# A change to a kernel

A Trainium2 kernel in Tile. Each change is traced through the code before it is run; then its result is given, and at the end why.

## The inputs

The reference program's inputs, by name, type and shape:

~~~text
L0_attn_hidden_states: float32 [2, 512, 512]
L0_attn_Wq: float32 [512, 4096]
L0_attn_bq: float32 [4096]
L0_attn_Wk: float32 [512, 4096]
L0_attn_bk: float32 [4096]
L0_attn_Wv: float32 [512, 4096]
L0_attn_bv: float32 [4096]
L0_attn_Wo: float32 [4096, 512]
L0_attn_bo: float32 [512]
L0_attn_gq: float32 [4096]
L0_attn_gk: float32 [4096]
L0_ffn_W_base: float32 [512, 512]
L0_ffn_b_base: float32 [512]
L0_ffn_W_gate: float32 [8, 512]
L0_ffn_W_thr: float32 [1, 512]
L0_ffn_b_thr: float32 [1]
L0_ffn_A: float32 [8, 16, 512]
L0_ffn_B: float32 [8, 512, 16]
~~~

## The kernel

This version passes the check below.

~~~python
from contextlib import ExitStack
import concourse.bass as bass
import concourse.tile as tile
from concourse import mybir
from concourse.bass import ts
from concourse.bass_isa import ReduceOp
from concourse.masks import make_identity
from concourse._compat import with_exitstack
F32 = mybir.dt.float32
AF = mybir.ActivationFunctionType
ALU = mybir.AluOpType
AX = mybir.AxisListType
P = 128
S = 512
D = 512
H = 32
INNER = H * P
NT = S // P
NK = D // P
GH = 4
E, R = 8, 16
ET = mybir.EngineType
IN_ORDER = {ET.PE, ET.DVE, ET.Activation, ET.Pool}
LN_EPS = 1e-5
RMS_EPS = 1e-6
@with_exitstack
def kernel_body(ctx: ExitStack, tc: tile.TileContext, x, wq, wk, wv, wo, vecs, rows, wbase, gates, bexp, out):
    nc = tc.nc
    B = x.shape[0]
    N = H * B
    const = ctx.enter_context(tc.tile_pool(name="const", bufs=1))
    xpool = ctx.enter_context(tc.tile_pool(name="xpool", bufs=B * NT))
    npool = ctx.enter_context(tc.tile_pool(name="npool", bufs=B * NK))
    vpool = ctx.enter_context(tc.tile_pool(name="vpool", bufs=2 * B * NT))
    qpool = ctx.enter_context(tc.tile_pool(name="qpool", bufs=5))
    kpool = ctx.enter_context(tc.tile_pool(name="kpool", bufs=5))
    opool = ctx.enter_context(tc.tile_pool(name="opool", bufs=GH * B + 10))
    spool = ctx.enter_context(tc.tile_pool(name="spool", bufs=3))
    tmp = ctx.enter_context(tc.tile_pool(name="tmp", bufs=6))
    wpool = ctx.enter_context(tc.tile_pool(name="wpool", bufs=4))
    small = ctx.enter_context(tc.tile_pool(name="small", bufs=4))
    psum = ctx.enter_context(tc.tile_pool(name="psum", bufs=4, space=bass.MemoryType.PSUM))
    dram = ctx.enter_context(tc.tile_pool(name="dram", bufs=1, space=bass.MemoryType.DRAM))
    def tt(name):
        return tmp.tile([P, 512], F32, tag="tmp", name=name)
    def wide(name):
        return spool.tile([P, NT, 512], F32, tag="wide", name=name)
    turn_of = [0]
    def pt(name, tag=None):
        if tag is None:
            tag = ("ps", "aux")[turn_of[0] % 2]
            turn_of[0] += 1
        return psum.tile([P, 512], F32, tag=tag, name=name)
    def load_x(b, t, name):
        xt = xpool.tile([P, D], F32, tag="x", name=f"{name}{b}_{t}")
        nc.sync.dma_start(out=xt, in_=x[b, ts(t, P), :])
        return xt
    def load_w(src, name):
        w = wpool.tile([P, 4, 512], F32, tag="w", name=name)
        nc.sync.dma_start(out=w, in_=src.rearrange("(c p) f -> p c f", p=P))
        return w
    xs = [[load_x(b, t, "x") for t in range(NT)] for b in range(B)]
    wq0 = load_w(wq[:, ts(0, GH * P)], "w_q0")
    ident = const.tile([P, P], F32, tag="ident", name="ident")
    make_identity(nc, ident)
    ones = const.tile([P, P], F32, tag="ones", name="ones")
    nc.gpsimd.memset(ones, 1.0)
    epst = const.tile([P, 3], F32, tag="epst", name="epst")
    nc.gpsimd.memset(epst[:, 0:1], LN_EPS)
    nc.gpsimd.memset(epst[:, 1:2], RMS_EPS)
    nc.gpsimd.memset(epst[:, 2:3], P * RMS_EPS)
    vec = const.tile([P, 5, H], F32, tag="vec", name="vec")
    nc.sync.dma_start(out=vec, in_=vecs)
    bq, bk, bv = (vec[:, i, :] for i in range(3))
    row = const.tile([P, 2 * D + 1], F32, tag="row", name="row")
    nc.sync.dma_start(out=row, in_=rows.partition_broadcast(P))
    bo_b, bbase_b, bthr = row[:, 0:D], row[:, D : 2 * D], row[:, 2 * D : 2 * D + 1]
    nbthr = const.tile([P, 1], F32, tag="nbthr", name="nbthr")
    gate_sb = const.tile([P, NK, E * R + E + 1], F32, tag="gate", name="gate_sb")
    nc.sync.dma_start(out=gate_sb, in_=gates.rearrange("(c p) f -> p c f", p=P))
    bexp_sb = const.tile([P, D], F32, tag="bexp", name="bexp_sb")
    nc.sync.dma_start(out=bexp_sb, in_=bexp)
    def norms(srcs, name):
        waiting = []
        def ready():
            i, mv, rs = waiting.pop(0)
            nc.vector.reciprocal(rs, rs)
            shift = small.tile([P, 1], F32, tag="shift", name=f"shift_{name}_{i}")
            nc.vector.scalar_tensor_tensor(shift, mv[:, 0:1], -1.0, rs, ALU.mult, ALU.mult)
            return i, rs, shift
        for i, src in enumerate(srcs):
            st = small.tile([P, 6], F32, tag="st", name=f"st_{name}_{i}")
            mv = small.tile([P, 2], F32, tag="mv", name=f"mv_{name}_{i}")
            nc.vector.bn_stats(st, src)
            nc.vector.bn_aggr(mv, st)
            rs = small.tile([P, 1], F32, tag="rs", name=f"rs_{name}_{i}")
            nc.scalar.activation(rs, mv[:, 1:2], AF.Sqrt, bias=epst[:, 0:1], scale=1.0)
            waiting.append((i, mv, rs))
            if i > 0:
                yield ready()
        yield ready()
    def norm_transposed(tiles, name, tag):
        n = wide(f"n_{name}")
        pss = [pt(f"nt_{name}_{c}", tag) for c in range(NK)]
        for i, rs, shift in norms(tiles, name):
            nc.scalar.activation(n[:, i, :], tiles[i], AF.Identity, bias=shift, scale=rs)
            for c in range(NK):
                nc.tensor.transpose(pss[c][:, ts(i, P)], n[:, i, ts(c, P)], ident)
        outs = []
        for c in range(NK):
            o = npool.tile([P, 512], F32, tag="nT", name=f"nT_{name}_{c}")
            if c % 2 == 0:
                nc.vector.tensor_copy(o, pss[c])
            else:
                nc.scalar.copy(o, pss[c])
            outs.append(o)
        return outs
    def project(xTs, w_src, bias, name, pool, keep, accs, first=None):
        for g in range(H // GH):
            w = first if g == 0 and first is not None else load_w(w_src[:, ts(g, GH * P)], f"w_{name}{g}")
            turns = [(j, b) for j in range(GH) for b in range(B)]
            if first is not None and g == 0:
                turns.sort(key=lambda turn: turn[1])
            for j, b in turns:
                h = g * GH + j
                if b == len(xTs):
                    xTs.append(norm_transposed(xs[b], f"a{b}", "aux"))
                ps = pt(f"ps_{name}{b}_{h}")
                for c in range(NK):
                    nc.tensor.matmul(ps, w[:, c, ts(j, P)], xTs[b][c], start=(c == 0), stop=(c == NK - 1))
                o = pool.tile([P, 512], F32, tag=name, name=f"{name}{b}_{h}")
                nc.vector.tensor_scalar(o, ps, bias[:, h : h + 1], None, ALU.add)
                nc.sync.dma_start(out=keep[b, h], in_=o)
                if h == 0:
                    nc.scalar.activation(accs[b], o, AF.Square)
                else:
                    sq = tt(f"sq_{name}{b}_{h}")
                    nc.scalar.activation(sq, o, AF.Square)
                    nc.gpsimd.tensor_tensor(accs[b], accs[b], sq, ALU.add)
                yield h, b
    def attention():
        xTs = [norm_transposed(xs[0], "a0", "aux")]
        nc.vector.tensor_scalar(nbthr, bthr, -1.0, None, ALU.mult)
        gqk = const.tile([P, H], F32, tag="gqk", name="gqk")
        nc.vector.tensor_tensor(gqk, vec[:, 3, :], vec[:, 4, :], ALU.mult)
        same = const.tile([P, 4, 32], F32, tag="same", name="same")
        for i in range(4):
            rows32 = slice(32 * i, 32 * i + 32)
            for j in range(4):
                nc.vector.tensor_copy(same[rows32, j, :], ident[rows32, rows32])
        rqs = [const.tile([P, 512], F32, tag=f"rq{b}", name=f"rq{b}") for b in range(B)]
        rks = [const.tile([P, NT], F32, tag=f"rk{b}", name=f"rk{b}") for b in range(B)]
        keptq = dram.tile([B, H, P, 512], F32, tag="q", name="keptq")
        keptk = dram.tile([B, H, P, 512], F32, tag="k", name="keptk")
        accq = [xpool.tile([P, 512], F32, tag="x", name=f"accq{b}") for b in range(B)]
        acck = [xpool.tile([P, 512], F32, tag="x", name=f"acck{b}") for b in range(B)]
        for _ in project(xTs, wq, bq, "q", qpool, keptq, accq, wq0):
            pass
        for turn in project(xTs, wk, bk, "k", kpool, keptk, acck):
            if turn == (1, 0):
                for b in range(B):
                    ssq = pt(f"ssq{b}")
                    nc.tensor.matmul(ssq, ones, accq[b], start=True, stop=True)
                    nc.scalar.activation(rqs[b], ssq, AF.Sqrt, bias=epst[:, 1:2], scale=1.0 / INNER)
                    nc.vector.reciprocal(rqs[b], rqs[b])
        def key_scales(b):
            ssk = pt(f"ssk{b}")
            for t in range(NT):
                nc.tensor.matmul(ssk[:, t : t + 1], acck[b][:, ts(t, P)], ones[:, 0:1], start=True, stop=True)
            nc.scalar.activation(rks[b], ssk[:, 0:NT], AF.Sqrt, bias=epst[:, 2:3], scale=float(P) / INNER)
            nc.vector.reciprocal(rks[b], rks[b])
        vs, wvs, wos = {}, {}, {}
        def load_wv(g):
            if g < H // GH:
                wvs[g] = load_w(wv[:, ts(g, GH * P)], f"wv{g}")
        def load_wo(g):
            wos[g] = load_w(wo[ts(g, GH * P), :], f"wo{g}")
        def values(g, n):
            b, t = divmod(n, NT)
            ps = pt(f"psv{b}_{g}_{t}")
            for c in range(NK):
                nc.tensor.matmul(ps, xTs[b][c][:, ts(t, P)], wvs[g][:, c, :], start=(c == 0), stop=(c == NK - 1))
            v = vpool.tile([P, 512], F32, tag="v", name=f"v{b}_{g}_{t}")
            nc.scalar.copy(v, ps)
            vs[b, g, t] = v
        qs, kk = {}, {}
        def fetch(i):
            h, b = divmod(i, B)
            k = kpool.tile([P, 512], F32, tag="k", name=f"kh{b}_{h}")
            nc.sync.dma_start(out=k, in_=keptk[b, h])
            q = qpool.tile([P, 512], F32, tag="q", name=f"qh{b}_{h}")
            nc.sync.dma_start(out=q, in_=keptq[b, h])
            qs[i], kk[i] = q, k
        def scaled(i):
            h, b = divmod(i, B)
            nc.vector.scalar_tensor_tensor(qs[i], qs[i], gqk[:, h : h + 1], rqs[b], ALU.mult, ALU.mult)
        ss, ms = {}, {}
        def scores(i):
            h, b = divmod(i, B)
            s = wide(f"s{b}_{h}")
            for k in range(NT):
                ps = pt(f"pss{b}_{h}_{k}")
                nc.tensor.matmul(ps, kk[i][:, ts(k, P)], qs[i], start=True, stop=True)
                nc.scalar.activation(s[:, k, :], ps, AF.Copy, scale=rks[b][:, k : k + 1])
            m = tt(f"m{b}_{h}")
            nc.vector.tensor_tensor(m, s[:, 0, :], s[:, 1, :], ALU.max)
            nc.vector.tensor_tensor(m, m, s[:, 2, :], ALU.max)
            nc.vector.tensor_tensor(m, m, s[:, 3, :], ALU.max)
            top = tt(f"top{b}_{h}")
            nc.gpsimd.partition_all_reduce(top, m, P, ReduceOp.max)
            ss[i], ms[i] = s, top
        def sums(i):
            s = ss[i]
            d = tt(f"d{i}")
            nc.vector.tensor_tensor(d, s[:, 0, :], s[:, 1, :], ALU.add)
            nc.vector.tensor_tensor(d, d, s[:, 2, :], ALU.add)
            nc.vector.tensor_tensor(d, d, s[:, 3, :], ALU.add)
            return d
        def turned(i, d):
            dT = tt(f"dT{i}")
            nc.vector.transpose(dT, d)
            part = small.tile([P, 16], F32, tag="part", name=f"part{i}")
            nc.vector.tensor_reduce(part, dT.rearrange("p (j r) -> p j r", r=32), AX.X, ALU.add)
            return part
        def reciprocals(i, part):
            psd = pt(f"psd{i}")
            nc.tensor.matmul(psd[:, 0:16], same.rearrange("p i c -> p (i c)"), part, start=True, stop=True)
            inv = small.tile([P, 16], F32, tag="inv", name=f"inv{i}")
            nc.vector.reciprocal(inv, psd[:, 0:16])
            r = tt(f"r{i}")
            nc.vector.transpose(
                r.rearrange("p (j c) -> p j c", c=32), inv.unsqueeze(2).to_broadcast([P, 16, 32])
            )
            return r
        def exponentials(i):
            s, top = ss[i], ms[i]
            nc.vector.tensor_tensor(s, s, top.unsqueeze(1).to_broadcast([P, NT, 512]), ALU.subtract)
            nc.scalar.activation(s, s, AF.Exp)
        os = {}
        def weighted(i):
            h, b = divmod(i, B)
            g, j = divmod(h, GH)
            po = pt(f"o{b}_{h}")
            for k in range(NT):
                nc.tensor.matmul(po, vs[b, g, k][:, ts(j, P)], ss[i][:, k, :], start=(k == 0), stop=(k == NT - 1))
            return po
        def divided(i, po, r):
            h, b = divmod(i, B)
            o = opool.tile([P, 512], F32, tag="o", name=f"oh{b}_{h}")
            nc.vector.tensor_tensor(o, po, r, ALU.mult)
            nc.scalar.activation(o, o, AF.Identity, bias=bv[:, h : h + 1], scale=1.0)
            os[b, h] = o
        ys = [xpool.tile([P, 512], F32, tag="x", name=f"y{n}") for n in range(B * NT)]
        def outward(g, n, tag=None):
            b, t = divmod(n, NT)
            ps = pt(f"psy{b}_{g}_{t}", tag)
            for j in range(GH):
                o = os[b, g * GH + j]
                nc.tensor.matmul(ps, o[:, ts(t, P)], wos[g][:, j, :], start=(j == 0), stop=(j == GH - 1))
            return lambda: nc.vector.tensor_tensor(ys[n], ps, bo_b if g == 0 else ys[n], ALU.add)
        G = GH * B
        NG = H // GH
        v_tasks = {i: [] for i in range(N)}
        for k in range(NT):
            v_tasks[k // 2].append((0, NT + k))
        for k in range(G):
            v_tasks[2 + k * 6 // G].append((1, k))
        for i in range(G, N - G):
            v_tasks[i].append((i // G + 1, i % G))
        o_tasks = {i: [] for i in range(N)}
        early = G * (NG - 2) * 7 // 8
        for k in range(G * (NG - 1)):
            i = G + k * 8 // 7 if k < early else N - G + (k - early) * G // (G * (NG - 1) - early)
            o_tasks[i].append((k // G, k % G))
        load_wv(0)
        load_wv(1)
        for i in range(3):
            fetch(i)
        for i in range(2):
            scaled(i)
        for n in range(NT):
            if n >= 2:
                key_scales(n - 2)
            values(0, n)
        scores(0)
        exponentials(0)
        for i in range(N):
            g, n = divmod(i, G)
            if i + 3 < N:
                fetch(i + 3)
            if i + 2 < N:
                scaled(i + 2)
            if n == 4:
                load_wo(g)
                load_wv(g + 2)
            d = sums(i)
            if i + 1 < N:
                scores(i + 1)
            adds = [outward(*task) for task in o_tasks[i]]
            for task in v_tasks[i]:
                values(*task)
            part = turned(i, d)
            if i + 1 < N:
                exponentials(i + 1)
            for add in adds:
                add()
            po = weighted(i)
            divided(i, po, reciprocals(i, part))
        again = [[kpool.tile([P, 512], F32, tag="k", name=f"xr{b}_{t}") for t in range(NT)] for b in range(B)]
        for b in range(B):
            for t in range(NT):
                nc.sync.dma_start(out=again[b][t], in_=x[b, ts(t, P), :])
        wb = load_w(wbase, "wb")
        adds = [outward(NG - 1, n, "ps") for n in range(NT)]
        for add in adds:
            add()
        adds = [outward(NG - 1, NT + n, "aux") for n in range(NT)]
        for b in range(B):
            x2 = ys[b * NT : (b + 1) * NT]
            for _ in residual(again[b], x2, f"r{b}"):
                pass
            if b == 0:
                first = ffn(0, x2, wb)
                next(first)
                for add in adds:
                    add()
                next(first)
            else:
                second = ffn(1, x2, wb)
                for part in (second, first, first, second, second):
                    next(part)
                for _ in first:
                    pass
                for _ in second:
                    pass
    def residual(xts, ys, name):
        waiting = []
        def add():
            i, rs = waiting.pop(0)
            nc.vector.scalar_tensor_tensor(ys[i], ys[i], rs, xts[i], ALU.mult, ALU.add)
            return i
        for i, rs, shift in norms(ys, name):
            nc.scalar.activation(xts[i], xts[i], AF.Identity, bias=shift, scale=1.0)
            if waiting:
                yield add()
            waiting.append((i, rs))
        yield add()
    def ffn(b, xs, w):
        xT = norm_transposed(xs, f"f{b}", "ps" if b == 0 else "aux")
        yield
        hs = tmp.tile([P, NT, E * R + E + 1], F32, tag="hs", name=f"hs{b}", bufs=1)
        for t in range(NT):
            ps = pt(f"hg{b}_{t}", "aux")
            for c in range(NK):
                nc.tensor.matmul(
                    ps[:, 0 : E * R + E + 1], xT[c][:, ts(t, P)], gate_sb[:, c, :], start=(c == 0), stop=(c == NK - 1)
                )
            nc.scalar.copy(hs[:, t, :], ps[:, 0 : E * R + E + 1])
        pss = []
        for t in range(NT):
            ps = pt(f"f{b}_{t}", "ps")
            for c in range(NK):
                nc.tensor.matmul(ps, xT[c][:, ts(t, P)], w[:, c, :], start=(c == 0), stop=False)
            pss.append(ps)
        yield
        def sm(name, n=NT):
            return small.tile([P, n], F32, tag=name, name=f"{name}{b}", bufs=1)
        def per_token(v):
            return v.unsqueeze(2).to_broadcast([P, NT, E])
        gl = hs[:, :, E * R : E * R + E]
        mx = sm("gmx")
        nc.vector.tensor_reduce(mx, gl, AX.X, ALU.max)
        ew = small.tile([P, NT, E], F32, tag="ew", name=f"ew{b}", bufs=1)
        nc.vector.tensor_tensor(ew, gl, per_token(mx), ALU.subtract)
        nc.scalar.activation(ew, ew, AF.Exp)
        thr = sm("thr")
        nc.scalar.activation(thr, hs[:, :, E * R + E], AF.Exp, bias=nbthr, scale=-1.0)
        nc.vector.tensor_scalar(thr, thr, 8.0, 8.0, ALU.mult, ALU.add)
        nc.vector.reciprocal(thr, thr)
        se = sm("gse")
        nc.vector.tensor_reduce(se, ew, AX.X, ALU.add)
        nc.vector.reciprocal(se, se)
        nc.vector.tensor_tensor(ew, ew, per_token(se), ALU.mult)
        nc.vector.tensor_tensor(ew, ew, per_token(thr), ALU.subtract)
        nc.vector.tensor_scalar(ew, ew, 0.0, None, ALU.max)
        ws = sm("gws")
        nc.vector.tensor_reduce(ws, ew, AX.X, ALU.add)
        iz = sm("giz")
        nc.vector.tensor_scalar(iz, ws, 0.0, None, ALU.is_equal)
        nc.vector.tensor_tensor(ws, ws, iz, ALU.add)
        nc.vector.reciprocal(ws, ws)
        nc.vector.tensor_scalar(ws, ws, 2.0, None, ALU.mult)
        nc.vector.tensor_tensor(ew, ew, per_token(ws), ALU.mult)
        pst = pt(f"hT{b}", "aux")
        for t in range(NT):
            hw = tt(f"hw{b}_{t}")
            nc.vector.tensor_tensor(
                hw[:, 0 : E * R].rearrange("p (e r) -> p e r", r=R),
                hs[:, t, 0 : E * R].rearrange("p (e r) -> p e r", r=R),
                ew[:, t, :].unsqueeze(2).to_broadcast([P, E, R]),
                ALU.mult,
            )
            nc.tensor.transpose(pst[:, ts(t, P)], hw[:, 0:P], ident)
        yield
        hT = tt(f"hwT{b}")
        nc.scalar.copy(hT, pst)
        zs = []
        for t in range(NT):
            nc.tensor.matmul(pss[t], hT[:, ts(t, P)], bexp_sb, start=False, stop=True)
            z = vpool.tile([P, 512], F32, tag="v", name=f"z{b}_{t}")
            nc.vector.tensor_tensor(z, pss[t], bbase_b, ALU.add)
            zs.append(z)
        yield
        for t in residual(xs, zs, f"z{b}"):
            nc.sync.dma_start(out=out[b, ts(t, P), :], in_=zs[t])
    with tc.manual_schedule(engines=IN_ORDER):
        attention()
def kernel(
    L0_attn_hidden_states, L0_attn_Wq, L0_attn_bq, L0_attn_Wk, L0_attn_bk, L0_attn_Wv, L0_attn_bv, L0_attn_Wo,
    L0_attn_bo, L0_attn_gq, L0_attn_gk, L0_ffn_W_base, L0_ffn_b_base, L0_ffn_W_gate, L0_ffn_W_thr, L0_ffn_b_thr,
    L0_ffn_A, L0_ffn_B,
):
    import numpy as np
    import concourse.bacc as bacc
    from concourse.bass_utils import run_bass_kernel_spmd
    head_vectors = [L0_attn_bq, L0_attn_bk, L0_attn_bv, L0_attn_gq, L0_attn_gk]
    arrays = {
        "x": L0_attn_hidden_states,
        "wq": L0_attn_Wq,
        "wk": L0_attn_Wk,
        "wv": L0_attn_Wv,
        "wo": L0_attn_Wo,
        "vecs": np.stack([np.asarray(v).reshape(H, P).T for v in head_vectors], axis=1),
        "rows": np.concatenate([np.asarray(v).reshape(-1) for v in (L0_attn_bo, L0_ffn_b_base, L0_ffn_b_thr)]),
        "wbase": np.asarray(L0_ffn_W_base).T,
        "gates": np.concatenate(
            [np.asarray(L0_ffn_A).reshape(E * R, D), np.asarray(L0_ffn_W_gate), np.asarray(L0_ffn_W_thr)], axis=0
        ).T,
        "bexp": np.asarray(L0_ffn_B).transpose(0, 2, 1).reshape(E * R, D),
    }
    arrays = {f"in_{k}": np.ascontiguousarray(v) for k, v in arrays.items()}
    shape = arrays["in_x"].shape
    nc = bacc.Bacc("TRN2", target_bir_lowering=False, num_devices=1)
    args = [nc.dram_tensor(k, v.shape, mybir.dt.from_np(v.dtype), kind="ExternalInput").ap() for k, v in arrays.items()]
    args.append(nc.dram_tensor("out", shape, F32, kind="ExternalOutput").ap())
    with tile.TileContext(nc) as tc:
        kernel_body(tc, *args)
    r = run_bass_kernel_spmd(nc, [arrays], core_ids=[0])
    return r.results[0]["out"]
~~~

## The check

Each version is built for the chip and then run in the instruction-level simulator with its race detector on. The run must end, and the outputs must be finite and agree with the reference within bounds. A version can fail by a data race, a semaphore race, a deadlock, NaN or inf, wrong values, a read of memory that it has not written, or a refusal by the build. The simulator fills memory that was never written with NaN and refuses most reads of bytes that still belong to an earlier tile. Tile gives a tile its slot at its first write; tiles of one tag take their slots in the order in which the code first writes them, while other ready work may be reordered; a deadlock over slots is found when the kernel is built.

## Change 1, to the kernel above

~~~diff
--- before.py
+++ after.py
@@ -115,29 +115,94 @@
                 nc.scalar.copy(o, pss[c])
             outs.append(o)
         return outs
-    def project(xTs, w_src, bias, name, pool, keep, accs, first=None):
-        for g in range(H // GH):
-            w = first if g == 0 and first is not None else load_w(w_src[:, ts(g, GH * P)], f"w_{name}{g}")
-            turns = [(j, b) for j in range(GH) for b in range(B)]
-            if first is not None and g == 0:
-                turns.sort(key=lambda turn: turn[1])
-            for j, b in turns:
+    def token_sums(xTs):
+        (b11, b21), (b12, b22) = ((xT[0:2], xT[2:4]) for xT in xTs)
+        first, second = wide("t12"), wide("t34")
+        t1, t2, t3, t4 = first[:, 0:2], first[:, 2:4], second[:, 0:2], second[:, 2:4]
+        for c in range(2):
+            nc.vector.tensor_tensor(t1[:, c], b12[c], b11[c], ALU.subtract)
+            nc.vector.tensor_tensor(t2[:, c], b22[c], t1[:, c], ALU.subtract)
+            nc.vector.tensor_tensor(t3[:, c], b22[c], b12[c], ALU.subtract)
+            nc.vector.tensor_tensor(t4[:, c], b21[c], t2[:, c], ALU.subtract)
+        return [[t[:, c] for c in range(2)] for t in (t1, t2, t3, t4)]
+    def weight_sums(w, name):
+        a11, a12, a21, a22 = w[:, 0:2, 0:256], w[:, 2:4, 0:256], w[:, 0:2, 256:512], w[:, 2:4, 256:512]
+        out = [vpool.tile([P, 2, 256], F32, tag="v", name=f"s{i + 1}_{name}") for i in range(4)]
+        s1, s2, s3, s4 = out
+        nc.gpsimd.tensor_tensor(s1, a21, a22, ALU.add)
+        nc.gpsimd.tensor_tensor(s2, s1, a11, ALU.subtract)
+        nc.gpsimd.tensor_tensor(s3, a11, a21, ALU.subtract)
+        nc.gpsimd.tensor_tensor(s4, a12, s2, ALU.subtract)
+        return [a11, a12, a22] + out
+    def project(xTs, sums, w_src, bias, step, name, pool, keep, accs, w):
+        G = H // GH
+        begun = set()
+        parts = weight_sums(w, f"{name}0")
+        for g in range(G):
+            a11, a12, a22, s1, s2, s3, s4 = parts
+            if g + 1 < G:
+                w = load_w(w_src[:, ts(g + 1, GH * P)], f"w_{name}{g + 1}")
+                parts = weight_sums(w, f"{name}{g + 1}")
+            def product(i, a, x, j):
+                ps = pt(f"p{i}_{name}{g}_{j}")
+                for c in range(2):
+                    nc.tensor.matmul(ps, a[:, c, ts(j, P)], x[c], start=(c == 0), stop=(c == 1))
+                return ps
+            def column(v, j):
+                return v[:, g * GH + j : g * GH + j + 1]
+            def tile_of(what, j):
+                return opool.tile([P, 512], F32, tag="o", name=f"{what}_{name}{g}_{j}")
+            def head(b, j):
+                return pool.tile([P, 512], F32, tag=name, name=f"{name}{b}_{g * GH + j}")
+            def keep_it(o, b, j):
                 h = g * GH + j
-                if b == len(xTs):
-                    xTs.append(norm_transposed(xs[b], f"a{b}", "aux"))
-                ps = pt(f"ps_{name}{b}_{h}")
-                for c in range(NK):
-                    nc.tensor.matmul(ps, w[:, c, ts(j, P)], xTs[b][c], start=(c == 0), stop=(c == NK - 1))
-                o = pool.tile([P, 512], F32, tag=name, name=f"{name}{b}_{h}")
-                nc.vector.tensor_scalar(o, ps, bias[:, h : h + 1], None, ALU.add)
                 nc.sync.dma_start(out=keep[b, h], in_=o)
-                if h == 0:
+                if b not in begun:
+                    begun.add(b)
                     nc.scalar.activation(accs[b], o, AF.Square)
                 else:
                     sq = tt(f"sq_{name}{b}_{h}")
                     nc.scalar.activation(sq, o, AF.Square)
                     nc.gpsimd.tensor_tensor(accs[b], accs[b], sq, ALU.add)
-                yield h, b
+            two = range(2)
+            u1 = [tile_of("u1", j) for j in two]
+            for j in two:
+                ps = product(1, a11, xTs[0][0:2], j)
+                nc.scalar.activation(u1[j], ps, AF.Identity, bias=column(bias, j), scale=1.0)
+            for j in two:
+                ps = product(2, a12, xTs[0][2:4], j)
+                o = head(0, j)
+                nc.vector.tensor_tensor(o, ps, u1[j], ALU.add)
+                keep_it(o, 0, j)
+            if len(xTs) < B:
+                xTs.append(norm_transposed(xs[1], "a1", "aux"))
+                sums.extend(token_sums(xTs))
+            t1, t2, t3, t4 = sums
+            u2 = [tile_of("u2", j) for j in two]
+            for j in two:
+                ps = product(6, s2, t2, j)
+                nc.vector.tensor_tensor(u2[j], ps, u1[j], ALU.add)
+            u3 = [tile_of("u3", j) for j in two]
+            for j in two:
+                ps = product(7, s3, t3, j)
+                nc.vector.scalar_tensor_tensor(u3[j], ps, column(step, j), u2[j], ALU.add, ALU.add)
+            for j in two:
+                ps = product(4, a22, t4, j)
+                o = head(0, j + 2)
+                nc.vector.tensor_tensor(o, ps, u3[j], ALU.add)
+                keep_it(o, 0, j + 2)
+            for j in two:
+                ps = product(5, s1, t1, j)
+                o = head(1, j + 2)
+                nc.vector.tensor_tensor(o, ps, u3[j], ALU.add)
+                nc.vector.tensor_tensor(u2[j], ps, u2[j], ALU.add)
+                keep_it(o, 1, j + 2)
+            for j in two:
+                ps = product(3, s4, xTs[1][2:4], j)
+                o = head(1, j)
+                nc.vector.tensor_tensor(o, ps, u2[j], ALU.add)
+                keep_it(o, 1, j)
+            yield g
     def attention():
         xTs = [norm_transposed(xs[0], "a0", "aux")]
         nc.vector.tensor_scalar(nbthr, bthr, -1.0, None, ALU.mult)
@@ -154,10 +219,16 @@
         keptk = dram.tile([B, H, P, 512], F32, tag="k", name="keptk")
         accq = [xpool.tile([P, 512], F32, tag="x", name=f"accq{b}") for b in range(B)]
         acck = [xpool.tile([P, 512], F32, tag="x", name=f"acck{b}") for b in range(B)]
-        for _ in project(xTs, wq, bq, "q", qpool, keptq, accq, wq0):
+        steps = const.tile([P, 2, H], F32, tag="steps", name="steps")
+        for i in range(2):
+            of, to = (v.rearrange("p (g j) -> p g j", j=GH) for v in (vec[:, i, :], steps[:, i, :]))
+            nc.vector.tensor_tensor(to[:, :, 0:2], of[:, :, 2:4], of[:, :, 0:2], ALU.subtract)
+        sums4 = []
+        for _ in project(xTs, sums4, wq, bq, steps[:, 0, :], "q", qpool, keptq, accq, wq0):
             pass
-        for turn in project(xTs, wk, bk, "k", kpool, keptk, acck):
-            if turn == (1, 0):
+        wk0 = load_w(wk[:, ts(0, GH * P)], "w_k0")
+        for g in project(xTs, sums4, wk, bk, steps[:, 1, :], "k", kpool, keptk, acck, wk0):
+            if g == 0:
                 for b in range(B):
                     ssq = pt(f"ssq{b}")
                     nc.tensor.matmul(ssq, ones, accq[b], start=True, stop=True)
~~~

### Trace

1. The diff, in order.
 - `project` loses its per-head loop. New are `token_sums` (two `wide` tiles from spool, 3 slots) and `weight_sums` (four `[P, 2, 256]` tiles, vpool tag `v`, 16 slots).
 - The new `project` uses opool tag `o` (18 slots) for u1, u2 and u3, tag `q` or `k` (5 slots) for heads, and PSUM tags `ps` and `aux` (4 banks each) for seven products. `begun` replaces the `h == 0` test.
 - `attention` gains the const tile `steps`, the list `sums4`, the load `wk0`, and the test `g == 0` for the `ssq` block.

2. Is the algebra right? A matmul computes `lhsT.T @ rhs`, so the rows of A are output columns. `a11 = w[:, 0:2, 0:256]` holds inputs 0 to 255 and heads 0 and 1, `a12` inputs 256 to 511 and the same heads, and `a21` and `a22` heads 2 and 3. `(b11, b21), (b12, b22)` are batch 0 chunks 0:2 and 2:4, then batch 1.
 With S2 = A21+A22-A11, T2 = B22-B12+B11, u2 = A11B11 + S2T2. Adding S3T3 = (A11-A21)(B22-B12) gives u3.
 `t4 = b21 - t2`, so A22·t4 is added and no sign is lost: C21 = u3 + A22(B21-T2). Expanding u3: A11B11 + (A21+A22-A11)(B22-B12+B11) + (A11-A21)(B22-B12) = A21B11 + A22(B22-B12+B11). Adding A22(B21-T2) leaves A21B11 + A22B21. Correct.
 C22 = u3 + (A21+A22)(B12-B11) = A21B12 + A22B22. Correct.
 C12: u2 + S1T1 = (A21+A22-A11)B22 + A11B12, and S4·B22 = (A12-A21-A22+A11)B22 leaves A11B12 + A12B22. Correct.

3. Does each head get its bias once? u1 carries bias of head 4g+j, so u2 does too. u3 adds `column(step, j)`, and `to[:, :, 0:2]` is `of[:, :, 2:4]` minus `of[:, :, 0:2]`, so column 4g+j holds bias(4g+j+2) minus bias(4g+j). Heads j+2 get their own bias. At g = 7, j = 1 the column is 29 and the target head 31. Columns 4g+2 and 4g+3 of `steps` are never written, and `column(step, j)` with j in 0, 1 never reads them, so no NaN enters.

4. Is an updated u2 read too early or too late? For product 5 the order is `o = ps + u3`, then `u2 = ps + u2`. u3 was formed from the old u2 in product 7, earlier on DVE, and product 3 reads the new u2. The in-place add reads and writes the same elements, and Tile orders the accesses. That is what C12 needs.

5. Are all heads kept and squared? Per group: batch 0 heads 0,1 then 2,3; batch 1 heads 2,3 then 0,1. Eight stores, 64 over eight groups, each `keep[b, h]` once. `accs[0]` is first written by Square of head 0, `accs[1]` by head 2, since `begun` is keyed by b. Both are written before any Pool add reads them. `begun` is local to each `project` call, so acck starts afresh.

6. Could the late first write of accq exhaust tag `x`? Eight slots hold xs. accq0 needs one, and batch 0's four tiles are last read in `norm_transposed(xs[0])`, earlier. accq1 and both acck find the remaining three. ys follow after the accumulators are read. Closed.

7. `wide` slots: n_a0, n_a1 and t12 fill three; t34 takes n_a0's, whose last reader is a PE transpose well before. t12 and t34 live until group 7 of k. `scores(0)` takes n_a1's slot; `scores(1)` needs one of theirs, and the last product on a t tile is issued before any score on in-order PE. No cycle.

8. Tag `v`: group g's four S tiles and g+1's four coexist, 8 of 16. Group 4's tiles reuse group 0's, which matmuls of group 0 released. `[P, 2, 256]` and `[P, 512]` are both 2048 bytes. Later the values tiles find S tiles released after k's group 7.
 Does Pool wait in a circle? `weight_sums(g+1)` waits for the load of w(g+1). That needs the slot of w(g-3), already read. Squares of group g wait behind it only for `tmp` slots, so ACT stalls at worst. No edge returns to the load. Closed.

9. Tag `o` takes 6 tiles per group out of 18, written in creation order: u1 by ACT, u2 by DVE, u3 by DVE. Heads rotate over 5 slots, released by the store DMA and the Square, neither of which depends on a later head.

10. PSUM: 14 products per group, two tiles at a time alternating `ps` and `aux`. Each is consumed by ACT or DVE before the next pair is consumed. Before the four `aux` tiles of a1, the earlier readers stand earlier on their engines, so four banks come free. A project takes 112 turns, an even count like the former 64, so later alternation keeps its parity. Each product is a start/stop group in its own bank, with `start=(c == 0)`; the PSUM page of the Trainium skill says such a first matmul clears the bits.

11. Operand rules: Pool reads `w` and writes SBUF only. DVE takes at most one PSUM input in each `tensor_tensor` and in the `scalar_tensor_tensor`; the PSUM page of the Trainium skill forbids only two. Matmul slices `a[:, c, ts(j, P)]` are 128 columns wide with j up to 1, inside 256.

12. SBUF in bytes per partition. Pools: 16+16+32+10+10+36+24+12+32 KiB = 192512. Const, padded to 32: 512+512+32+640+4128+32+2208+2048+128+512+4096+64, plus 256 for `steps`, = 15168. `hs` 2208, small 1024+288. Total 211200. The SBUF page of the Trainium skill gives about 208 KiB = 212992 usable. About 1,600 bytes remain, and growth is 256.

13. Do reads precede writers elsewhere? `sums` is filled in place in group 0 of q by `sums.extend(token_sums(xTs))`; k receives the same list with len(xTs) = 2 and skips it. The `ssq` block runs after q is complete, at k's g = 0. Fetches read keptq and keptk after all stores, as tiles Tile tracks.

14. Weighing: the riskiest new access is t34 and the S tiles reusing slots, closed by the in-order PE reads in steps 7 and 8. The rounding growth of one fp32 level is modest, with space margin second. No fault was found; the forecast is a pass.

Verdict before the run: it passes the check (chance of passing: 87 in 100).

### Result

The version passed the check. It also gave the right result on a Trainium2 chip.

## Why change 1 passed

A near version read memory that it had not written, or went out of bounds:

~~~text
RuntimeError: Attempt to read data for sbuf tensor accq1_229 (id: 51) accessed memory that's potentially conflicting with
  - x0_1_95 (line 55, id: 7)
~~~

From that version to this one:

~~~diff
--- before.py
+++ after.py
@@ -137,4 +137,5 @@
     def project(xTs, sums, w_src, bias, step, name, pool, keep, accs, w):
         G = H // GH
+        begun = set()
         parts = weight_sums(w, f"{name}0")
         for g in range(G):
@@ -157,5 +158,6 @@
                 h = g * GH + j
                 nc.sync.dma_start(out=keep[b, h], in_=o)
-                if h == 0:
+                if b not in begun:
+                    begun.add(b)
                     nc.scalar.activation(accs[b], o, AF.Square)
                 else:
~~~

The new order of heads is the delicate place. In each group, batch 0 keeps heads 0 and 1 and then 2 and 3, but batch 1 keeps `j + 2` from product 5 before `j` from product 3. Its first head is therefore head 2. The code's rule is that the first Square for a batch must write `accs[b]`, because every later head runs `nc.gpsimd.tensor_tensor(accs[b], accs[b], sq, ALU.add)`, which reads it. `if b not in begun` keys that on the batch, so head 2 of batch 1 initialises `accs[1]`, and `begun` is new in each `project` call, so `acck` starts afresh.

The near version kept `if h == 0`. For batch 1, heads 2 and 3 went to the `else` branch before head 0, so Pool read `accq1` before any Square had written it. The message names exactly that: a read of `accq1_229` in bytes that conflict with `x0_1_95`, an earlier tile of tag `x`, whose eight slots first hold `xs`. Had the read been let through, head 0's Square would later have overwritten what heads 2 and 3 had added (not run).

The rest holds as well: the four block products expand to the plain ones, `steps` supplies the bias difference, and the S, u and head tiles have enough slots.

The trace in hindsight. The forecast was right. Step 5 decided it: it lists batch 1 as heads 2,3 then 0,1, sees `accs[1]` first written by the Square of head 2, and credits `begun` keyed by b. That is the line the near version lacked. Step 14 ranks `t34` and the S tiles as riskiest instead, though step 5 had already closed the real place.

Recounted: 14 products per group and 112 turns per `project`, 64 stores, column 29 for head 31, and 211200 bytes with about 1,600 left of about 212,800.

The result settles the open doubts on slot cycles (steps 7 to 9), space (step 12) and rounding growth (step 14). The chip run is reported to give the right result too.

To carry over. When a change reorders the turns that feed an accumulator, find for each accumulator the first turn in the new order, and check that the branch which writes rather than adds is taken on that turn.
